# A change to a kernel

A Trainium2 kernel in raw Bass. Each change is traced through the code before it is run; then its result is given, and at the end why.

## The inputs

From the reference program:

~~~python
kernel_name = 'mk_metaformer_d1_conv_nchw256_cc0a94'
~~~

The reference program's inputs, by name, type and shape:

~~~text
x: float32 [8, 256, 64, 64]
L0_conv_dw_w: float32 [256, 1, 3, 3]
L0_conv_dw_b: float32 [256]
L0_conv_om_w: float32 [216, 256]
L0_conv_om_b: float32 [216]
L0_conv_vp_w: float32 [256, 256]
L0_conv_vp_b: float32 [256]
L0_conv_op_w: float32 [256, 256]
L0_conv_op_b: float32 [256]
L0_ffn_gate_w: float32 [256, 8]
L0_ffn_gate_b: float32 [8]
L0_ffn_w1: float32 [8, 256, 1024]
L0_ffn_b1: float32 [8, 1024]
L0_ffn_w2: float32 [8, 1024, 256]
L0_ffn_b2: float32 [8, 256]
~~~

## The kernel

This version passes the check below. Parts that the changes do not touch are left out, as marked.

~~~python
from contextlib import ExitStack
import concourse.bass as bass
from concourse import mybir
ALU = mybir.AluOpType
ACT = mybir.ActivationFunctionType
AX = mybir.AxisListType
F32 = mybir.dt.float32
BF16 = mybir.dt.bfloat16
F32R = mybir.dt.float32r
I32 = mybir.dt.int32
U32 = mybir.dt.uint32
P = 128
TM = 512
G, PT = 8, 9
HALO = 2
BH, BW = 6, 8
RH, RW = BH + 2 * HALO, BW + 2 * HALO
Q = RH * RW
NPOS = BH * BW
TAPS = 25
TAPP = 32
PARTS = 3
def conv_features(nc, x, dw_w, dw_b, om_w, om_b, vp_w, vp_b, ident_d, mean_d,
                  v_pad, om_raw, taps_t, routed_x, room, passed):
    B, C, HW = x.shape
    W = 64
    H = HW // W
    KC = C // P
    RC = 512 // W
    N = RC * W
    NCH = HW // N
    NT = N // P
    OM = om_w.shape[1]
    TG = NT * G
    TK = 3 * PT
    WP = W + 2 * HALO
    VR = v_pad.shape[1]
    ZB = 2048
    LR = HW // C // NCH
    XM = W // (C // H)
    PE_TAPS = (0, 1)
    DVE_TAPS = tuple(t for t in range(9) if t not in PE_TAPS)
    DWN = KC * len(DVE_TAPS)
    with ExitStack() as ctx:
        def sb(name, shape, dt=F32):
            return ctx.enter_context(nc.sbuf_tensor(name, shape, dt))
        def ps(name, shape):
            return ctx.enter_context(nc.psum_tensor(name, shape, F32))
        def sem(name):
            return ctx.enter_context(nc.semaphore(name))
        ident = sb("p1_ident", [P, P])
        mean_w = sb("mean_w", [P, P])
        ones = sb("ones", [P, P])
        ones_r = sb("ones_r", [P, P], F32R)
        dw_sb = sb("dw_sb", [P, KC, 9])
        dwb_sb = sb("dwb_sb", [P, KC])
        dwb_col = sb("dwb_col", [P, KC, P])
        dw_diag = sb("dw_diag", [P, len(PE_TAPS), KC, P])
        om_sb = sb("om_sb", [P, KC, OM])
        omb_sb = sb("omb_sb", [P, OM])
        omb_sum = sb("omb_sum", [P, OM])
        omb_row = sb("omb_row", [P, 2, OM], F32R)
        vp_sb = sb("vp_sb", [P, KC, C])
        vpb_bc = sb("vpb_bc", [P, C])
        X = sb("X", [P, 2, KC, N])
        SQ = sb("SQ", [P, KC, N])
        eps = sb("eps", [P, 1])
        minus = sb("minus", [P, 1])
        OVER = sb("OVER", [P, TG, 2 * PT])
        OUT = sb("OUT", [P, 2])
        STD = sb("STD", [P, NT])
        RSTD = sb("RSTD", [P, 2, NT])
        XL = sb("XL", [P, 2, KC, H + 2, W + 2])
        F = sb("F", [P, 2, KC, N])
        OMS = sb("OMS", [P, 2, NT, OM])
        VS = sb("VS", [P, 2, NT, C])
        TENT = sb("TENT", [P, 2, 3, TG, 2 * PT])
        MTX = sb("MTX", [P, TG, 3, PT])
        RM = sb("RM", [P, 3, TG, 3, PT])
        K = sb("K", [P, 2, TG, TAPP])
        KS = sb("KS", [P, KC, N])
        KB = sb("KB", [P, 2, PARTS, KC, N], BF16)
        zero = sb("zero", [P, ZB])
        psM = ps("psM", [P, N])
        psV = psM[:, :NT]
        psVal = ps("psVal", [P, NT, C])
        psO = ps("psO", [P, N])
        psK = ps("psK", [P, KC, N])
        psF = ps("psF", [P, KC, N])
        const_in, zeroed, prep = sem("const_in"), sem("zeroed"), sem("prep")
        x_in = [sem(f"x_in{i}") for i in range(2)]
        mean_done, sub_done, sq_done, var_done = sem("mean_done"), sem("sub_done"), sem("sq_done"), sem("var_done")
        std_done, rstd_done = sem("std_done"), sem("rstd_done")
        v_mm, v_ready, turned, xl_done = sem("v_mm"), sem("v_ready"), sem("turned"), sem("xl_done")
        v_st = [sem(f"v_st{i}") for i in range(2)]
        diag_mm, dw_step, om_mm, om_out = sem("diag_mm"), sem("dw_step"), sem("om_mm"), sem("om_out")
        om_st = [sem(f"om_st{i}") for i in range(2)]
        tent_step, tent_done, mtx_done, rm_done = sem("tent_step"), sem("tent_done"), sem("mtx_done"), sem("rm_done")
        k_clr, k_first, k_add, tr_mm = sem("k_clr"), sem("k_first"), sem("k_add"), sem("tr_mm")
        ks_high, rest, ks_mid, ks_ready = sem("ks_high"), sem("rest"), sem("ks_mid"), sem("ks_ready")
        ks_st = [sem(f"ks_st{i}") for i in range(2)]
        fill_st = sem("fill_st")
        block = ctx.enter_context(nc.Block())
        LOAD, NORM, VALUE, DIAG, CONV = -2, -1, 0, NCH - 1, NCH
        OFFSETS, WEIGHTS, SUMS, SPLIT, LOWEST = NCH + 1, NCH + 2, NCH + 3, NCH + 4, NCH + 5
        CONSTS, ZEROS = 16 * 9, 8
        def stage(i, e, s, lag):
            d, c = divmod(s - lag, NCH)
            if isinstance(i, int) and not 0 <= i + d < B:
                return []
            return [(i + d, c, (i + d) * NCH + c, (e + d) % 2)]
        def stream(eng, step):
            for s in range(LOAD, NCH):
                step(0, 0, s)
            for s in range(NCH):
                step(1, 1, s)
            with eng.Fori(1, B // 2 - 1) as j:
                for e in range(2):
                    for s in range(NCH):
                        step(2 * j + e, e, s)
            for i in range(B - 2, B + 2):
                for s in range(NCH):
                    step(i, i % 2, s)
        def reach(eng, which, count):
            if not isinstance(count, int) or count > 0:
                eng.wait_ge(which, count)
        def stores(n, c, each):
            return n * (each * NCH // 2) + each * (c // 2)
        @block.sync
        def _(sp):
            sp.wait_ge(zeroed, ZEROS)
            loads = [(ident[:], ident_d), (mean_w[:], mean_d),
                     (dw_sb[:], dw_w.rearrange("(h p) t -> p h t", p=P)), (dwb_sb[:], dw_b),
                     (om_sb[:], om_w.rearrange("(h p) o -> p h o", p=P)),
                     (vp_sb[:], vp_w.rearrange("(h p) o -> p h o", p=P)),
                     (omb_sb[0:1], om_b.partition_broadcast(1)), (omb_sb[32:33], om_b.partition_broadcast(1)),
                     (vpb_bc[:], vp_b.partition_broadcast(P))]
            for dst, src in loads:
                sp.dma_start(dst, src).then_inc(const_in, 16)
            def step(i, e, s):
                for n, c, q, par in stage(i, e, s, LOWEST):
                    sp.wait_ge(ks_ready, q + 1)
                    sp.dma_start(taps_t[n, :, :, N * c:N * (c + 1)].rearrange("r p w -> p r w"),
                                 KB[:, c % 2].rearrange("p r h w -> p (r h) w")).then_inc(ks_st[c % 2], 16)
                for n, c, q, par in stage(i, e, s, VALUE):
                    sp.wait_ge(v_ready, q + 1)
                    for r in range(2):
                        y = HALO + RC * c + r
                        sp.dma_start(
                            v_pad[n, y:y + 2 * NT - 1:2, HALO:HALO + W, :].rearrange("t w c -> w t c"),
                            VS[W * r:W * (r + 1), c % 2]).then_inc(v_st[c % 2], 16)
                for n, c, q, par in stage(i, e, s, OFFSETS):
                    sp.wait_ge(om_out, 2 * q + 2)
                    sp.dma_start(om_raw[n, NT * c:NT * (c + 1)].rearrange("t p o -> p t o"), OMS[:, c % 2]) \
                        .then_inc(om_st[c % 2], 16)
                for n, c, q, par in stage(i, e, s, LOAD):
                    reach(sp, turned, q - 1)
                    sp.dma_start(X[:, c % 2], x[n, :, N * c:N * (c + 1)].rearrange("(h p) w -> p h w", p=P)) \
# ... lines 159 to 165 left out
        def _(act):
# ... lines 167 to 184 left out
            def fill(n, c):
                if c < 2:
                    at, size = ((0, top), (VR * side - below, below))[c]
                    act.dma_start(vflat[n, at:at + size].rearrange("(p z) -> p z", p=P), zero[:, :size // P]) \
                        .then_inc(fill_st, 16)
                elif c == 2:
                    sides = vflat[n, 3 * side - HALO * C:3 * side - HALO * C + (H - 1) * side].rearrange(
                        "(y z) -> y z", z=side)[:, :2 * HALO * C]
                    act.dma_start(sides, zero[:H - 1, :2 * HALO * C]).then_inc(fill_st, 16)
                elif c < 3 + fills:
                    act.dma_start(xz[n, c - 3], zero[:]).then_inc(fill_st, 16)
            def offsets(i, e, s, r):
                for n, c, q, par in stage(i, e, s, OFFSETS):
                    if r == 0:
                        reach(act, mtx_done, q - 1)
                        reach(act, om_st[c % 2], stores(n, c, 16))
                    act.wait_ge(om_mm, 2 * q + r + 1)
                    nc.scalar.activation(OMS[:, c % 2, 2 * r:2 * r + 2].rearrange("p t o -> p (t o)"), psO[:, :2 * OM],
                                         ACT.Copy).then_inc(om_out, 1)
            def step(i, e, s):
                for n, c, q, par in stage(i, e, s, VALUE):
                    act.wait_ge(var_done, q + 1)
                    reach(act, rstd_done, q)
                    nc.scalar.activation(STD[:], psV, ACT.Sqrt, bias=eps[:]).then_inc(std_done, 1)
                    fill(n, c)
                for n, c, q, par in stage(i, e, s, WEIGHTS):
# ... lines 211 to 215 left out
                    nc.scalar.activation(tent[:, 1], off, ACT.Abs).then_inc(tent_step, 1)
                    nc.scalar.activation(tent[:, 0], off, ACT.Relu, scale=-1.0)
                    nc.scalar.activation(tent[:, 2], off, ACT.Relu)
                    act.wait_ge(tent_step, q + 1)
                    nc.scalar.activation(OVER[:], tent[:, 1], ACT.Relu, bias=minus[:], accum_out=OUT[:, c % 2:c % 2 + 1])
                    nc.scalar.activation(tent[:, 1], tent[:, 1], ACT.Identity, scale=-1.0, bias=1.0) \
                        .then_inc(tent_done, 1)
                offsets(i, e, s, 0)
# ... lines 224 to 383 left out
            def value(i, e, s, t):
                for n, c, q, par in stage(i, e, s, VALUE):
                    if t == 0:
                        dve.wait_ge(v_mm, q + 1)
                        dve.wait_ge(rstd_done, q + 1)
                        reach(dve, v_st[c % 2], stores(n, c, 32))
                    ins = nc.vector.scalar_tensor_tensor(VS[:, c % 2, t], psVal[:, t], RSTD[:, c % 2, t:t + 1],
                                                         vpb_bc[:], ALU.mult, ALU.add)
                    if t == NT - 1:
                        ins.then_inc(v_ready, 1)
            def add(i, e, s, m):
                for n, c, q, par in stage(i, e, s, SUMS):
                    j, k = divmod(m + 1, 3)
                    if m == 0:
                        dve.wait_ge(k_first, q + 1)
                        dve.wait_ge(rm_done, 3 * q + 3)
                    else:
                        dve.wait_ge(k_add, q * 8 + m)
                    at = 5 * k + j
                    kk = K[:, c % 2, :, at:at + 15].rearrange("p t (v u) -> p t u v", u=5)[:, :, 0:3]
                    nc.vector.tensor_tensor(kk, kk, RM[:, j, :, k].rearrange("p t (a b) -> p t a b", a=3),
                                            ALU.add).then_inc(k_add, 1)
# ... lines 406 to 438 left out
def deform(nc, x, op_w, op_b, select_d, v_pad, taps_t, x1, passed):
    B, C, HW = x.shape
    W = 64
    H = HW // W
    KC = C // P
    NBX = W // BW
    NBY = -(-H // BH)
    CG = C // G
    GH = G // KC
    APOS = 4
    AB = NPOS // APOS
    STRIP = 3
    LAST = H - BH * (NBY - 1)
    SELW = select_d.shape[1]
    TR = PARTS * TAPP
    XS = 4
    WP, VR = v_pad.shape[2], v_pad.shape[1]
    NM = BH * W
    strips = [range(y, min(y + STRIP, NBY)) for y in range(0, NBY, STRIP)]
    NS = len(strips)
    NU = NS * KC
    NBK = STRIP * NBX
    ROWS = KC * NBY
    assert NS % 2 == 0 and AB % 2 == 0 and ROWS % 2 == 0
    with ExitStack() as ctx:
        def sb(name, shape, dt=F32):
            return ctx.enter_context(nc.sbuf_tensor(name, shape, dt))
        def ps(name, shape):
            return ctx.enter_context(nc.psum_tensor(name, shape, F32))
        def sem(name):
            return ctx.enter_context(nc.semaphore(name))
        V = sb("V", [Q, 2, NBK, C])
        KT = sb("KT", [TR, 2, GH, STRIP * BH, W], BF16)
        A = sb("A", [Q, 2, GH, NBK, NPOS])
        D = sb("D", [P, 2, KC, STRIP * BH, W])
        XR = sb("XR", [P, XS, KC, NM])
        op_sb = sb("op_sb", [P, KC, C])
        opb_sb = sb("opb_sb", [P, KC])
        SELF = sb("SELF", [TR, SELW])
        SEL = sb("SEL", [TR, SELW], BF16)
        psA = ps("psA", [P, 4, 512])
        psD = ps("psD", [P, 2, 512])
        psP = ps("psP", [P, KC, 512])
        w_in, sel_done = sem("w_in"), sem("sel_done")
        v_in = [sem(f"v_in{i}") for i in range(2)]
# ... lines 484 to 491 left out
        V_IMG = [16 * RH * sum(len(strips[s]) for s in range(k, NS, 2)) for k in range(2)]
        KT_IMG = 16 * PARTS * NU // 2
        A_IMG = NU * AB
        def height(by):
            return BH if by < NBY - 1 else LAST
        def row_at(s, h, i):
            return KC * strips[s][0] + h * len(strips[s]) + i
        def rows_through(u):
            s, h = divmod(u, KC)
            return row_at(s, h, len(strips[s]))
        def share(s, i):
            k = len(strips[s])
            return range(AB * i // k, AB * (i + 1) // k)
        def images(eng, image):
            if B > 1:
                with eng.Fori(0, B - 1) as n:
                    image(n, False)
            image(B - 1, True)
# ... lines 510 to 514 left out
            def load_values(n, s):
                for i, by in enumerate(strips[s]):
                    for r in range(RH):
                        corner = v_pad[n, BH * by + r, 0, 0:1]
                        src = bass.AP(corner.tensor, corner.offset, [[C, RW], [BW * C, NBX], [1, C]])
                        sp.dma_start(V[r:r + RH * (RW - 1) + 1:RH, s % 2, NBX * i:NBX * (i + 1)], src) \
                            .then_inc(v_in[s % 2], 16)
            load_values(0, 0)
            load_values(0, 1)
            def image(n, last):
                for s in range(NS):
                    if s + 2 < NS or not last:
                        sp.wait_ge(d_mm, n * ROWS + rows_through(KC * s + KC - 1))
                        sp.sem_inc(passed, 1)
                        load_values(n + (s + 2) // NS, (s + 2) % NS)
# ... lines 530 to 533 left out
            def columns(ap, n, by):
                return ap[n, :, NM * by:NM * by + W * height(by)].rearrange("(h p) w -> p h w", p=P)
            with pool.Fori(0, B) as n:
                def load(by):
                    k = by % XS
                    pool.wait_ge(x1_st[k], n * (16 * uses[k]) + 16 * (by // XS))
                    pool.sem_inc(passed, 1)
                    pool.dma_start(XR[:, k, :, :W * height(by)], columns(x, n, by)).then_inc(xr_in[k], 16)
# ... lines 542 to 552 left out
        def blocks_at(s, b):
            py = b * APOS // BW
            return len(strips[s]) - (strips[s][-1] == NBY - 1 and py >= LAST)
# ... lines 556 to 570 left out
        def copy_outputs(eng, who, n, s, h, i):
            r = row_at(s, h, i)
            eng.wait_ge(d_mm, n * ROWS + r + 1)
            if h == 0:
                eng.wait_ge(p_mm, n * ROWS + (KC * strips[s - 2][-1] + KC if s >= 2 else 0))
            rows = height(strips[s][i])
            dst = D[:, s % 2, h, BH * i:BH * i + rows].rearrange("q y (b x) -> q y b x", b=NBX)
            src = psD[:, r % 2, :NPOS * NBX].rearrange("q (b y x) -> q y b x", b=NBX, y=BH)[:, :rows]
            if who:
                nc.vector.tensor_copy(dst, src).then_inc(d_out[1], 1)
            else:
                nc.scalar.activation(dst, src, ACT.Copy).then_inc(d_out[0], 1)
        def following(n, u, last):
            return [] if last and u + 1 == NU else [(n + (u + 1) // NU, (u + 1) % NU)]
        def copies(eng, who, n, s, h, i, last):
            if row_at(s, h, i) % 2 == who:
                copy_outputs(eng, who, n, s, h, i)
            for m, v in following(n, KC * s + h, last):
                for b in share(s, i):
                    if b % 2 == who:
                        copy_matrices(eng, who, m, v, b)
# ... lines 592 to 594 left out
            def load_taps(n, u):
                s, h = divmod(u, KC)
                c0 = NM * strips[s][0]
                size = W * sum(height(by) for by in strips[s])
                for r in range(PARTS):
                    act.dma_start(KT[TAPP * r:TAPP * (r + 1), u % 2].rearrange("p g y w -> p g (y w)")[:, :, :size],
                                  parts[n, r, h, :, :, c0:c0 + size]).then_inc(kt_in[u % 2], 16)
# ... lines 602 to 607 left out
            def image(n, last):
                for s in range(NS):
                    for h in range(KC):
                        u = KC * s + h
                        for i in range(len(strips[s])):
                            copies(act, 0, n, s, h, i, last)
                        if u + 3 < NU or not last:
                            act.wait_ge(a_mm, n * A_IMG + AB * (u + 2))
                            act.sem_inc(passed, 1)
                            load_taps(n + (u + 3) // NU, (u + 3) % NU)
# ... lines 618 to 624 left out
            def residual(n, by):
                k, size = by % XS, W * height(by)
                dve.wait_ge(xr_in[k], n * (16 * len(range(k, NBY, XS))) + 16 * (by // XS) + 16)
                for m in range(KC):
                    dve.wait_ge(p_mm, n * ROWS + KC * by + m + 1)
                    xs = XR[:, k, m, :size]
                    nc.vector.scalar_tensor_tensor(xs, psP[:, m, :size], opb_sb[:, m:m + 1], xs, ALU.add, ALU.add) \
                        .then_inc(res_done, 1)
            def image(n, last):
                for s in range(NS):
                    for h in range(KC):
                        for i in range(len(strips[s])):
                            copies(dve, 1, n, s, h, i, last)
                            if s and h == 0:
                                residual(n, strips[s - 1][i])
                    if s and len(strips[s - 1]) > len(strips[s]):
                        residual(n, strips[s - 1][-1])
                for by in strips[-1]:
                    residual(n, by)
            images(dve, image)
        @block.tensor
        def _(pe):
# ... lines 647 to 679 left out
            def project(n, s, i):
# ... lines 681 to 685 left out
                for m in range(KC):
                    pe.wait_ge(res_done, n * ROWS + max(KC * by + m - 1, 0))
                    for h in range(KC):
                        prod = nc.tensor.matmul(
                            psP[:, m, :size], op_sb[:, h, P * m:P * (m + 1)],
                            D[:, s % 2, h, BH * i:BH * i + height(by)].rearrange("p y w -> p (y w)"),
                            start=(h == 0), stop=(h == KC - 1))
                    prod.then_inc(p_mm, 1)
            for b in range(AB):
                matrices(0, 0, b)
# ... lines 696 to 710 left out
def resample(nc, x, op_w, op_b, ident_d, pix, geo, v_pad, om_raw, sampled, x1, flag):
    B, C, HW = x.shape
    W = 64
    KC = C // P
    TI = HW // P
    WP = v_pad.shape[2]
    CG = C // G
    NK = 4 * PT
    GO = 3 * PT
    TOP = float(W + 2)
    values = v_pad.rearrange("n y w (g c) -> (n y w g) c", g=G)
    om_t = om_raw.rearrange("n t p o -> (n t) p o")
    with ExitStack() as ctx:
        def sb(name, shape, dt=F32):
            return ctx.enter_context(nc.sbuf_tensor("f_" + name, shape, dt))
        def sem(name):
            return ctx.enter_context(nc.semaphore("f_" + name))
# ... lines 728 to 730 left out
        PIX = sb("PIX", [P, 2, PT])
        OMG = sb("OMG", [P, GO])
        GEO = sb("GEO", [P, 2])
        XY = sb("XY", [P, 2, PT])
        II = sb("II", [P, 2, PT], I32)
        FL = sb("FL", [P, 2, PT])
        OV = sb("OV", [P, 2, PT])
        FR = sb("FR", [P, 2, 2, PT])
        ROW = sb("ROW", [P, PT])
        IDX = sb("IDX", [P, 4, PT], U32)
        WC = sb("WC", [P, 4, PT])
        GV = sb("GV", [P, NK, CG])
        ACC = sb("ACC", [P, CG])
        ST = sb("ST", [P, C])
        SC = sb("SC", [P, KC, P])
        XR = sb("XR", [P, KC, P])
        psT = ctx.enter_context(nc.psum_tensor("f_psT", [P, KC, P], F32))
        psP = ctx.enter_context(nc.psum_tensor("f_psP", [P, KC, P], F32))
# ... lines 749 to 751 left out
        DS = 13
# ... lines 753 to 799 left out
        def _(dve):
            V = nc.vector
# ... lines 802 to 808 left out
                        def run(ins):
                            done[0] += 1
                            ins.then_inc(step, 1)
                            dve.wait_ge(step, k * DS + done[0])
# ... lines 813 to 861 left out
        def _(act):
            fast = act.value_load(flag, min_val=0, max_val=1)
            with act.If(fast < 1):
                with act.Fori(0, B * TI) as k:
                    act.wait_ge(turned, k + 1)
                    nc.scalar.activation(SC[:], psT[:], ACT.Copy).then_inc(copied, 1)
def route(nc, x1, gate_w, gate_b, cst, xe, CAP, NJ, tables, yrow, wgt, passed):
    B, C, HW = x1.shape
    E = gate_b.shape[0]
    KC = C // P
    N = 512
    NT = N // P
    NCH = HW // N
    NK = B * NCH
    NTOK = NK * NT
    KMAX = CAP // TM
    with ExitStack() as ctx:
        def sb(name, shape, dt=F32):
            return ctx.enter_context(nc.sbuf_tensor(name, shape, dt))
        def ps(name, shape):
            return ctx.enter_context(nc.psum_tensor(name, shape, F32))
        def sem(name):
            return ctx.enter_context(nc.semaphore(name))
# ... lines 885 to 897 left out
        XC = sb("XC", [P, 2, KC, N])
        ST = sb("ST", [P, NT, 6])
        MV = sb("MV", [P, NT, 2])
        STD = sb("p3_STD", [P, NT])
        RS = sb("RS", [P, 2, NT])
        NB = sb("NB", [P, 2, NT])
        XT = sb("XT", [P, 2, NT, C])
        LT = sb("LT", [P, NT, E])
        MX = sb("MX", [P, NT])
        EQ = sb("EQ", [P, NT, E])
        FI = sb("FI", [P, NT])
        OH = sb("OH", [P, NT + 1, E], BF16)
        PO = sb("PO", [P, NT, E])
        PB = sb("PB", [P, NT, E])
        POS = sb("POS", [P, NT])
        ROW = sb("ROW", [P, NT])
        KEEP = sb("KEEP", [P, NT])
        IDX = sb("IDX", [P, 2, NT], U32)
        cnt = sb("cnt", [P, E])
        LALL = sb("LALL", [P, NTOK, E])
        OHALL = sb("OHALL", [P, NTOK, E])
        PALL = sb("PALL", [P, NTOK])
        small = sb("small", [P, 8, E])
        CMP = sb("CMP", [P, E, KMAX])
        JC = sb("JC", [P, NJ, E])
        JT = sb("JT", [P, 4, NJ])
        W1 = sb("W1", [P, NTOK])
        psT = ps("psT", [P, 2, 2, 2, C])
        psG = ps("psG", [P, 2, NT, 512 // NT])
        psC = ps("psC", [P, NT + 1, E])
        c_in, zeroed = sem("c_in"), sem("p3_zeroed")
        x_in = [sem(f"p3_x_in{i}") for i in range(2)]
# ... lines 930 to 938 left out
        NC_IN = 16 * (len(consts) + len(rows) + 1)
        DCH = 13
        def chunks(eng, front, back):
            front(0, 0)
            if B > 1:
                with eng.Fori(0, B - 1) as n:
                    for c in range(NCH):
                        front(n + (c + 1) // NCH, (c + 1) % NCH)
                        back(n, c)
            for c in range(NCH):
                if c + 1 < NCH:
                    front(B - 1, c + 1)
                back(B - 1, c)
        @block.sync
        def _(sp):
            for dst, src in consts:
                sp.dma_start(dst[:], src).then_inc(c_in, 16)
            for dst, src in rows:
                sp.dma_start(dst[:], src.partition_broadcast(P)).then_inc(c_in, 16)
            sp.dma_start(gw[:], gate_w.rearrange("(h p) e -> p h e", p=P)).then_inc(c_in, 16)
            with sp.Fori(0, B) as n:
                for c in range(NCH):
                    sp.wait_ge(g_mm, n * NCH + max(c - 1, 0))
                    sp.dma_start(XC[:, c % 2], x1[n, :, N * c:N * (c + 1)].rearrange("(h p) w -> p h w", p=P)) \
                        .then_inc(x_in[c % 2], 16)
# ... lines 964 to 985 left out
            def count(n, c):
                pe.wait_ge(oh_done, n * NCH + c + 1)
                nc.tensor.matmul(psC[:], tri[:], OH[:], start=True, stop=True)
                for t in range(NT):
                    last = nc.tensor.matmul(psC[:, t + 1:], ones_b[:],
                                            OH[:, t:t + 1].broadcast_to([P, NT - t, E]),
                                            start=False, stop=True, skip_group_check=True)
                last.then_inc(c_mm, 1)
            chunks(pe, turn, count)
        @block.scalar
        def _(act):
            act.wait_ge(zeroed, 5)
            with act.Fori(0, B) as n:
                for c in range(NCH):
                    act.wait_ge(mv_done, n * (NT * NCH) + NT * (c + 1))
                    nc.scalar.activation(STD[:], MV[:, :, 1], ACT.Sqrt, bias=eps[:]).then_inc(std_done, 1)
                    act.wait_ge(nb_done, n * NCH + c + 1)
                    act.wait_ge(sc_st[c % 2], n * (16 * NT * NCH // 2) + 16 * NT * (c // 2))
                    for t in range(NT):
                        nc.scalar.activation(XT[:, c % 2, t], psT[:, c % 2, t // 2, t % 2], ACT.Identity,
                                             bias=NB[:, c % 2, t:t + 1], scale=RS[:, c % 2, t:t + 1]) \
                            .then_inc(xt_done, 1)
            act.wait_ge(fin, 2)
# ... lines 1009 to 1028 left out
        def _(dve):
            dve.wait_ge(c_in, NC_IN)
            dve.wait_ge(zeroed, 5)
            def over(ap, k):
                return ap.unsqueeze(1).broadcast_to([P, k, E])
            def per(ap, k):
                return ap.unsqueeze(2).broadcast_to([P, k, E])
            V = nc.vector
            V.tensor_copy(tri[:], trif[:]).then_inc(gw_done, 1)
            dve.wait_ge(gw_mm, 1)
            for h in range(KC):
                V.scalar_tensor_tensor(gw[:, h], psC[:, 0], -1.0 / C, gw[:, h], ALU.mult, ALU.add).then_inc(gw_done, 1)
            def statistics(n, c):
                dve.wait_ge(t_mm, n * NCH + c + 1)
                for t in range(NT):
                    V.bn_stats(ST[:, t], psT[:, c % 2, t // 2, t % 2]).then_inc(st_done, 1)
                    yield
                dve.wait_ge(st_done, n * (NT * NCH) + NT * (c + 1))
                dve.sem_inc(passed, 1)
                for t in range(NT):
                    V.bn_aggr(MV[:, t], ST[:, t]).then_inc(mv_done, 1)
            def scales(n, c):
                dve.wait_ge(std_done, n * NCH + c + 1)
                dve.wait_ge(xt_done, n * (NT * NCH) + NT * max(c - 1, 0))
                V.reciprocal(RS[:, c % 2], STD[:]).then_inc(rs_done, 1)
                dve.wait_ge(rs_done, n * NCH + c + 1)
                V.scalar_tensor_tensor(NB[:, c % 2], MV[:, :, 0], -1.0, RS[:, c % 2], ALU.mult, ALU.mult) \
                    .then_inc(nb_done, 1)
            def places(n, c, between, beside):
                base = n * (DCH * NCH) + DCH * c
                done = [0]
                def step(ins):
                    done[0] += 1
                    ins.then_inc(pos_step, 1)
                    if done[0] < 6:
                        next(between, None)
                    dve.wait_ge(pos_step, base + done[0])
                dve.wait_ge(rs_done, n * NCH + c + 1)
                dve.wait_ge(g_mm, n * NCH + c + 1)
                tiles = bass.ds(n * (NT * NCH) + NT * c, NT)
                step(V.tensor_tensor(LT[:], psG[:, c % 2, :, :E], per(RS[:, c % 2], NT), ALU.mult))
                step(V.tensor_tensor(LT[:], LT[:], over(gb[:], NT), ALU.add))
                V.tensor_copy(LALL[:, tiles], LT[:])
                step(V.tensor_reduce(MX[:], LT[:], AX.X, ALU.max))
                step(V.tensor_tensor(EQ[:], LT[:], per(MX[:], NT), ALU.is_equal))
                step(V.tensor_tensor(EQ[:], EQ[:], over(rank[:], NT), ALU.mult))
                step(V.tensor_reduce(FI[:], EQ[:], AX.X, ALU.max))
                V.tensor_tensor(OH[:, :NT], EQ[:], per(FI[:], NT), ALU.is_equal).then_inc(oh_done, 1)
                for _ in between:
                    pass
                dve.wait_ge(oh_done, n * NCH + c + 1)
                V.tensor_copy(OHALL[:, tiles], OH[:, :NT])
                step(V.tensor_tensor(PB[:], OH[:, :NT], over(ebase[:], NT), ALU.mult))
                V.tensor_reduce(ROW[:], PB[:], AX.X, ALU.add)
                dve.wait_ge(c_mm, n * NCH + c + 1)
                step(V.tensor_tensor(PO[:], psC[:, :NT], over(cnt[:], NT), ALU.add))
                step(V.tensor_tensor(PO[:], PO[:], OH[:, :NT], ALU.mult))
                V.tensor_tensor(cnt[:], cnt[:], psC[:, NT], ALU.add)
                step(V.tensor_reduce(POS[:], PO[:], AX.X, ALU.add))
                beside()
                V.tensor_copy(PALL[:, tiles], POS[:])
                V.tensor_scalar(KEEP[:], POS[:], float(CAP), None, ALU.is_lt)
                step(V.tensor_tensor(ROW[:], ROW[:], own[:, tiles], ALU.subtract))
                step(V.tensor_tensor(ROW[:], ROW[:], POS[:], ALU.add))
                step(V.tensor_tensor(ROW[:], ROW[:], KEEP[:], ALU.mult))
                assert done[0] == DCH
                dve.wait_ge(sc_st[c % 2], n * (16 * NT * NCH // 2) + 16 * NT * (c // 2))
                V.tensor_tensor(IDX[:, c % 2], ROW[:], own[:, tiles], ALU.add).then_inc(idx_done, 1)
            def image(n, last):
                for c in range(NCH):
                    following = [] if last and c + 1 == NCH else [(n + (c + 1) // NCH, (c + 1) % NCH)]
                    between = iter(())
                    for at in following:
                        between = statistics(*at)
                    places(n, c, between, lambda: [scales(*at) for at in following])
            for _ in statistics(0, 0):
                pass
            scales(0, 0)
            if B > 1:
                with dve.Fori(0, B - 1) as n:
                    image(n, False)
            image(B - 1, True)
            dve.wait_ge(idx_done, NK)
            done = [0]
            def last(ins):
                done[0] += 1
                ins.then_inc(fin, 1)
                dve.wait_ge(fin, done[0])
            last(V.tensor_reduce(W1[:], LALL[:], AX.X, ALU.max))
            last(V.tensor_tensor(LALL[:], LALL[:], per(W1[:], NTOK), ALU.subtract))
            kept, ntile, first, end = small[:, 0], small[:, 1], small[:, 2], small[:, 3]
            last(V.tensor_scalar(kept, cnt[:], float(CAP), None, ALU.min))
            last(V.tensor_tensor(CMP[:], kept.unsqueeze(2).broadcast_to([P, E, KMAX]),
                                 steps[:].unsqueeze(1).broadcast_to([P, E, KMAX]), ALU.is_gt))
            last(V.tensor_reduce(ntile, CMP[:], AX.X, ALU.add))
            last(V.memset(first, 0.0))
            for e in range(1, E):
                last(V.tensor_tensor(first[:, e:e + 1], first[:, e - 1:e], ntile[:, e - 1:e], ALU.add))
            last(V.tensor_tensor(end, first, ntile, ALU.add))
            last(V.tensor_tensor(JC[:], jota[:].unsqueeze(2).broadcast_to([P, NJ, E]), over(end, NJ), ALU.is_ge))
            last(V.tensor_reduce(JT[:, 0], JC[:], AX.X, ALU.add))
            last(V.tensor_tensor(JC[:], JC[:], over(ntile, NJ), ALU.mult))
            last(V.tensor_reduce(JT[:, 1], JC[:], AX.X, ALU.add))
            last(V.tensor_tensor(JT[:, 1], jota[:], JT[:, 1], ALU.subtract))
            last(V.tensor_scalar(JT[:, 0], JT[:, 0], float(E - 1), None, ALU.min))
            last(V.tensor_scalar(JT[:, 1], JT[:, 1], float(KMAX - 1), float(TM), ALU.min, ALU.mult))
            last(V.scalar_tensor_tensor(JT[:, 2], JT[:, 0], float(CAP), JT[:, 1], ALU.mult, ALU.add))
            last(V.tensor_copy(tables[:, 0], JT[0:1, 0]))
            last(V.tensor_copy(tables[:, 1], JT[0:1, 2]))
            last(V.tensor_tensor(OHALL[:], OHALL[:], over(first, NTOK), ALU.mult))
            last(V.tensor_reduce(own[:], OHALL[:], AX.X, ALU.add))
            last(V.scalar_tensor_tensor(own[:], own[:], float(TM), PALL[:], ALU.mult, ALU.add))
            last(V.tensor_scalar(PALL[:], PALL[:], float(CAP), None, ALU.is_lt))
            last(V.tensor_tensor(yrow[:], own[:], PALL[:], ALU.mult))
            dve.wait_ge(fin_act, 1)
            last(V.tensor_reduce(W1[:], LALL[:], AX.X, ALU.add))
            last(V.reciprocal(W1[:], W1[:]))
            last(V.tensor_tensor(wgt[:], W1[:], PALL[:], ALU.mult))
def experts(nc, xe, w1, b1, w2, b2, ident_d, ye, CAP, NJ, tables, room, passed):
    E, C, FF = w1.shape
    KC = C // P
    FC = FF // P
    NT = TM // P
    HB = 4
    assert NJ % 2 == 1
    with ExitStack() as ctx:
        def sb(name, shape, dt=F32):
            return ctx.enter_context(nc.sbuf_tensor(name, shape, dt))
        def ps(name, shape):
            return ctx.enter_context(nc.psum_tensor(name, shape, F32))
        def sem(name):
            return ctx.enter_context(nc.semaphore(name))
        ident = sb("p4_ident", [P, P])
        W1 = sb("w1_sb", [P, 2, KC, FF])
        W2 = sb("w2_sb", [P, 2, FC, C])
        W1S = sb("w1_split", [P, 2, 2, KC, FF], F32R)
        W2S = sb("w2_split", [P, 2, 2, FC, C], F32R)
        B1 = sb("b1_sb", [P, 2, FC])
        B2 = sb("b2_sb", [P, 2, C])
        XR = sb("p4_XR", [P, 2, NT, C])
        XS = sb("x_split", [P, 2, KC, TM], F32R)
        HM = sb("HM", [P, HB, TM])
        HS = sb("h_split", [P, 2, FC, TM], F32R)
        Y = sb("Y", [P, 2, NT, C])
        ABS = sb("ABS", [P, NT, C])
        ASUM = sb("ASUM", [P, 1])
        psT = ps("p4_psT", [P, KC, TM])
        psH = ps("psH", [P, 2, TM])
        psY = ps("psY", [P, NT, 512])
        id_in, zeroed = sem("id_in"), sem("p4_zeroed")
        w_in = [sem(f"p4_w_in{i}") for i in range(2)]
        b_in = [sem(f"p4_b_in{i}") for i in range(2)]
        x_in = [sem(f"p4_x_in{i}") for i in range(2)]
        y_st = [sem(f"y_st{i}") for i in range(2)]
        t_mm, x_high, x_low, w_high, w_low, h_mm, h_out, h_high, h_low, y_mm, y_out, abs_out, sum_done = (
            sem(n) for n in ("p4_t_mm", "x_high", "x_low", "w_high", "w_low", "h_mm", "h_out", "h_high",
                             "h_low", "y_mm", "y_out", "abs_out", "sum_done"))
        block = ctx.enter_context(nc.Block())
        def tiles(eng, tile):
            with eng.Fori(0, (NJ - 1) // 2) as i:
                tile(2 * i, 0, i, False)
                tile(2 * i + 1, 1, i, False)
            tile(NJ - 1, 0, (NJ - 1) // 2, True)
        @block.sync
        def _(sp):
            sp.dma_start(ident[:], ident_d).then_inc(id_in, 16)
            def load(j, s, before):
                expert = sp.value_load(tables[0:1, 0, bass.ds(j, 1)], min_val=0, max_val=E - 1)
                row = sp.value_load(tables[0:1, 1, bass.ds(j, 1)], min_val=0, max_val=E * CAP - TM)
                if before is not None:
                    sp.wait_ge(t_mm, before)
                    sp.sem_inc(passed, 1)
                sp.dma_start(XR[:, s], xe[bass.ds(row, TM), :].rearrange("(t p) c -> p t c", p=P)) \
                    .then_inc(x_in[s], 16)
                if before is not None:
                    sp.wait_ge(w_low, 2 * before)
                    sp.sem_inc(passed, 1)
                sp.dma_start(W1[:, s], w1[bass.ds(expert, 1)].rearrange("e (h p) f -> p (e h) f", p=P)) \
                    .then_inc(w_in[s], 16)
                sp.dma_start(W2[:, s], w2[bass.ds(expert, 1)].rearrange("e (m p) c -> p (e m) c", p=P)) \
                    .then_inc(w_in[s], 16)
                if before is not None:
                    sp.wait_ge(y_out, before)
                    sp.sem_inc(passed, 1)
                sp.dma_start(B1[:, s], b1[bass.ds(expert, 1)].rearrange("e p m -> p (e m)")).then_inc(b_in[s], 16)
                sp.dma_start(B2[:, s], b2[bass.ds(expert, 1)].rearrange("e c -> (e c)").partition_broadcast(P)) \
                    .then_inc(b_in[s], 16)
            for s in range(2):
                load(s, s, None)
            with sp.Fori(0, (NJ - 3) // 2) as i:
                for s in range(2):
                    load(2 * i + s + 2, s, 2 * i + s + 1)
            load(NJ - 1, 0, NJ - 2)
        @block.gpsimd
        def _(pool):
            nc.gpsimd.memset(room[:, 0:1], 0.0).then_inc(zeroed, 1)
            nc.gpsimd.memset(Y[:, 1], 0.0).then_inc(zeroed, 1)
            pool.wait_ge(zeroed, 2)
            def add_sum(j):
                pool.wait_ge(abs_out, j + 1)
                pool.wait_ge(sum_done, j)
                nc.gpsimd.tensor_tensor(room[:, 0:1], room[:, 0:1], ASUM[:], ALU.add).then_inc(sum_done, 1)
            def tile(j, s, i, last):
                pool.wait_ge(y_out, j + 1)
                pool.dma_start(ye[bass.ds(j * TM, TM), :].rearrange("(t p) c -> p t c", p=P), Y[:, s]) \
                    .then_inc(y_st[s], 16)
                add_sum(j)
            tiles(pool, tile)
            add_sum(NJ)
            for s in range(2):
                pool.wait_ge(y_st[s], 16 * ((NJ + 1 - s) // 2))
        @block.tensor
        def _(pe):
            def product(out, a, b, start, stop):
                nc.tensor.matmul(out, a[0], b[0], start=start, stop=False)
                nc.tensor.matmul(out, a[0], b[1], start=False, stop=False)
                return nc.tensor.matmul(out, a[1], b[0], start=False, stop=stop)
            def turn(j, s, i):
                pe.wait_ge(x_in[s], i * 16 + 16)
                pe.wait_ge(x_low, j)
                for h in range(KC):
                    for t in range(NT):
                        last = nc.tensor.transpose(psT[:, h, P * t:P * (t + 1)],
                                                   XR[:, s, t, P * h:P * (h + 1)], ident[:])
                last.then_inc(t_mm, 1)
            def hidden(j, s):
                for done, count in ((x_high, j + 1), (x_low, j + 1), (w_high, 2 * j + 1), (w_low, 2 * j + 1)):
                    pe.wait_ge(done, count)
                for m in range(FC):
                    pe.wait_ge(h_out, j * FC + max(m - 1, 0))
                    for h in range(KC):
                        prod = product(psH[:, m % 2], [W1S[:, s, k, h, P * m:P * (m + 1)] for k in range(2)],
                                       [XS[:, k, h] for k in range(2)], h == 0, h == KC - 1)
                    prod.then_inc(h_mm, 1)
            def output(j, s):
                pe.wait_ge(w_high, 2 * j + 2)
                pe.wait_ge(w_low, 2 * j + 2)
                pe.wait_ge(y_out, j)
                for m in range(FC):
                    pe.wait_ge(h_high, j * FC + m + 1)
                    pe.wait_ge(h_low, j * FC + m + 1)
                    for t in range(NT):
                        prod = product(psY[:, t, :C], [HS[:, k, m, P * t:P * (t + 1)] for k in range(2)],
                                       [W2S[:, s, k, m] for k in range(2)], m == 0, m == FC - 1)
                prod.then_inc(y_mm, 1)
            pe.wait_ge(id_in, 16)
            turn(0, 0, 0)
            def tile(j, s, i, last):
                hidden(j, s)
                if not last:
                    turn(j + 1, 1 - s, i + s)
                output(j, s)
            tiles(pe, tile)
        @block.scalar
        def _(act):
            def columns(j):
                act.wait_ge(t_mm, j + 1)
                act.wait_ge(h_mm, j * FC)
                nc.scalar.activation(XS[:, 0], psT[:], ACT.Copy).then_inc(x_high, 1)
            def absolute(j, s):
                act.wait_ge(y_out, j)
                act.wait_ge(sum_done, j)
                nc.scalar.activation(ABS[:], Y[:, s], ACT.Abs, accum_out=ASUM[:]).then_inc(abs_out, 1)
            def high_hidden(j, m):
                act.wait_ge(h_out, j * FC + m + 1)
                nc.scalar.activation(HS[:, 0, m], HM[:, m % HB], ACT.Copy).then_inc(h_high, 1)
            def high_weights(j, s, i):
                act.wait_ge(w_in[s], i * 32 + 32)
                for w, parts in ((W1, W1S), (W2, W2S)):
                    nc.scalar.activation(parts[:, s, 0], w[:, s], ACT.Copy).then_inc(w_high, 1)
            act.wait_ge(zeroed, 2)
            columns(0)
            high_weights(0, 0, 0)
            def tile(j, s, i, last):
                act.wait_ge(b_in[s], i * 32 + 32)
                act.wait_ge(y_mm, j)
                for m in range(FC):
                    act.wait_ge(h_mm, j * FC + m + 1)
                    act.wait_ge(h_low, j * FC + max(m - HB + 1, 0))
                    nc.scalar.activation(HM[:, m % HB], psH[:, m % 2], ACT.Relu, bias=B1[:, s, m:m + 1]) \
                        .then_inc(h_out, 1)
                    if m == 0:
                        absolute(j, 1 - s)
                    else:
                        high_hidden(j, m - 1)
                high_hidden(j, FC - 1)
                if not last:
                    columns(j + 1)
                    high_weights(j + 1, 1 - s, i + s)
            tiles(act, tile)
            absolute(NJ, 0)
        @block.vector
        def _(dve):
            def low(part, whole, high):
                return nc.vector.tensor_tensor(part, whole, high, ALU.subtract)
            def low_columns(j):
                dve.wait_ge(x_high, j + 1)
                low(XS[:, 1], psT[:], XS[:, 0]).then_inc(x_low, 1)
            def low_weights(j, s, i):
                for k, (w, parts) in enumerate(((W1, W1S), (W2, W2S))):
                    dve.wait_ge(w_in[s], i * 32 + 32)
                    dve.wait_ge(w_high, 2 * j + k + 1)
                    low(parts[:, s, 1], w[:, s], parts[:, s, 0]).then_inc(w_low, 1)
            low_columns(0)
            low_weights(0, 0, 0)
            def tile(j, s, i, last):
                dve.wait_ge(y_mm, j)
                for m in range(FC):
                    dve.wait_ge(h_high, j * FC + m + 1)
                    low(HS[:, 1, m], HM[:, m % HB], HS[:, 0, m]).then_inc(h_low, 1)
                if not last:
                    low_columns(j + 1)
                    low_weights(j + 1, 1 - s, i + s)
                dve.wait_ge(y_mm, j + 1)
                dve.wait_ge(b_in[s], i * 32 + 32)
                dve.wait_ge(y_st[s], i * 16)
                dve.wait_ge(abs_out, j + 1)
                nc.vector.tensor_tensor(Y[:, s], psY[:, :, :C], B2[:, s].unsqueeze(1).broadcast_to([P, NT, C]), ALU.add) \
                    .then_inc(y_out, 1)
            tiles(dve, tile)
def all_partitions(nc, ident_d, values, flag, op, limit, compare, tag):
    with ExitStack() as ctx:
        ident = ctx.enter_context(nc.sbuf_tensor(f"{tag}_ident", [P, P], F32))
        red = ctx.enter_context(nc.sbuf_tensor(f"{tag}_red", [1, 2], F32))
        row = ctx.enter_context(nc.psum_tensor(f"{tag}_row", [P, P], F32))
        id_in, step = (ctx.enter_context(nc.semaphore(f"{tag}_{n}")) for n in ("in", "step"))
        block = ctx.enter_context(nc.Block())
        @block.sync
        def _(sp):
            sp.dma_start(ident[:], ident_d).then_inc(id_in, 16)
        @block.tensor
        def _(pe):
            pe.wait_ge(id_in, 16)
            nc.tensor.transpose(row[0:1], values, ident[:]).then_inc(step, 1)
        @block.vector
        def _(dve):
            dve.wait_ge(step, 1)
            nc.vector.tensor_reduce(red[:, 0:1], row[0:1], AX.X, op).then_inc(step, 1)
            dve.wait_ge(step, 2)
            nc.vector.tensor_scalar(red[:, 1:2], red[:, 0:1], limit, None, compare).then_inc(step, 1)
            dve.wait_ge(step, 3)
            nc.vector.tensor_copy(flag, red[:, 1:2]).then_inc(step, 1)
            dve.wait_ge(step, 4)
def combine(nc, x1, ye, ident_d, out, yrow, wgt, flag, passed, HUGE=3.4028234663852886e38):
    B, C, HW = x1.shape
    KC = C // P
    N = 512
    NT = N // P
    NCH = HW // N
    with ExitStack() as ctx:
        def sb(name, shape, dt=F32):
            return ctx.enter_context(nc.sbuf_tensor(name, shape, dt))
        def ps(name, shape):
            return ctx.enter_context(nc.psum_tensor(name, shape, F32))
        def sem(name):
            return ctx.enter_context(nc.semaphore(name))
        ident = sb("p5_ident", [P, P])
        YG = sb("YG", [P, 4, NT, C])
        XC = sb("p5_XC", [P, 4, KC, N])
        PART = sb("PART", [P, 2, NT, C])
        TEST = sb("TEST", [P, NT, C])
        IDX = sb("p5_IDX", [P, 4, NT], U32)
        WS = sb("WS", [P, 4, NT])
        psT = ps("p5_psT", [P, 2, KC, N])
        id_in = sem("p5_id_in")
        g_in = [sem(f"g_in{i}") for i in range(4)]
        x_in = [sem(f"p5_x_in{i}") for i in range(4)]
        o_st = [sem(f"o_st{i}") for i in range(4)]
        pick, scaled, clean, t_mm, added, fix = (sem(n) for n in ("pick", "scaled", "clean", "p5_t_mm", "added", "fix"))
        block = ctx.enter_context(nc.Block())
        assert NCH % 4 == 0
        QS = NCH // 4
        @block.sync
        def _(sp):
            sp.dma_start(ident[:], ident_d).then_inc(id_in, 16)
            with sp.Fori(0, B) as n:
                for c in range(NCH):
                    sp.wait_ge(o_st[c % 4], n * (16 * QS) + 16 * (c // 4))
                    sp.dma_start(XC[:, c % 4], x1[n, :, N * c:N * (c + 1)].rearrange("(h p) w -> p h w", p=P)) \
                        .then_inc(x_in[c % 4], 16)
        @block.gpsimd
        def _(pool):
            with pool.Fori(0, B) as n:
                for c in range(NCH):
                    pool.wait_ge(pick, n * NCH + c + 1)
                    pool.wait_ge(t_mm, n * NCH + max(c - 3, 0))
                    pool.sem_inc(passed, 1)
                    for t in range(NT):
                        pool.indirect_dma_start(
                            out=YG[:, c % 4, t], out_offset=None, in_=ye,
                            in_offset=bass.IndirectOffsetOnAxis(ap=IDX[:, c % 4, t:t + 1], axis=0)) \
                            .then_inc(g_in[c % 4], 16)
        def store(act, n, c):
            act.wait_ge(added, n * NCH + c + 1)
            act.dma_start(out[n, :, N * c:N * (c + 1)].rearrange("(h p) w -> p h w", p=P), XC[:, c % 4]) \
                .then_inc(o_st[c % 4], 16)
        @block.scalar
        def _(act):
            with act.Fori(0, B) as n:
                for c in range(NCH):
                    act.wait_ge(g_in[c % 4], n * (16 * NT * QS) + 16 * NT * (c // 4 + 1))
                    for t in range(NT):
                        last = nc.scalar.activation(YG[:, c % 4, t], YG[:, c % 4, t], ACT.Copy,
                                                    scale=WS[:, c % 4, t:t + 1])
                    last.then_inc(scaled, 1)
                    if c >= 1:
                        store(act, n, c - 1)
                store(act, n, NCH - 1)
            for s in range(4):
                act.wait_ge(o_st[s], 16 * QS * B)
        @block.tensor
        def _(pe):
            pe.wait_ge(id_in, 16)
            with pe.Fori(0, B) as n:
                for c in range(NCH):
                    pe.wait_ge(clean, n * NCH + c + 1)
                    pe.wait_ge(added, n * NCH + max(c - 1, 0))
                    for h in range(KC):
                        for t in range(NT):
                            last = nc.tensor.transpose(psT[:, c % 2, h, P * t:P * (t + 1)],
                                                       YG[:, c % 4, t, P * h:P * (h + 1)], ident[:])
                    last.then_inc(t_mm, 1)
        @block.vector
        def _(dve):
            V = nc.vector
            finite = dve.value_load(flag, min_val=0, max_val=1)
            def choose(n, c):
                dve.wait_ge(scaled, n * NCH + max(c - 3, 0))
                tiles = bass.ds(n * (NT * NCH) + NT * c, NT)
                V.tensor_copy(WS[:, c % 4], wgt[:, tiles])
                V.tensor_copy(IDX[:, c % 4], yrow[:, tiles]).then_inc(pick, 1)
# ... lines 1460 to 1470 left out
                        def step(ins):
                            done[0] += 1
                            ins.then_inc(fix, 1)
                            dve.wait_ge(fix, n * (10 * NCH) + 10 * c + done[0])
# ... lines 1475 to 1487 left out
def metaformer_layer(nc, x, dw_w, dw_b, om_w, om_b, vp_w, vp_b, op_w, op_b, gate_w, gate_b, w1, b1, w2, b2,
                     cst, out):
    B, C, HW = x.shape
    W = 64
    H = HW // W
    T = B * HW
    E = w1.shape[0]
    CAP = -(-5 * T // (4 * E))
    NJ = T // TM + E - 1
    OM = om_w.shape[1]
    rows = BH * -(-H // BH) + 2 * HALO
    assert CAP % TM == 0 and T % TM == 0
    def dram(name, shape, dt=F32):
        return nc.dram_tensor(name, shape, dt, kind="Internal").ap()
# ... lines 1502 to 1506 left out
    xe = dram("xe", (E * CAP + T, C))
    ye = dram("ye", (NJ * TM, C))
    with ExitStack() as ctx:
        def sb(name, shape, dt=F32):
            return ctx.enter_context(nc.sbuf_tensor(name, shape, dt))
        passed = ctx.enter_context(nc.semaphore("passed"))
# ... lines 1513 to 1527 left out
def constants(np, B, H, W, C, E):
    T = B * H * W
# ... lines 1530 to 1543 left out
    made = {
        "ident": np.eye(P), "mean": np.full((P, P), 1 / C), "select": select, "pix": pix,
        "geo": geo.reshape(-1, 2), "tri": np.triu(np.ones((P, P)), 1), "own": E * cap + np.arange(T // P)[None] * P + p[:, None],
        "rank": E - np.arange(E), "ebase": np.arange(E) * cap, "steps": np.arange(cap // TM) * TM,
        "jota": np.arange(T // TM + E - 1),
    }
    return {k: v.astype(np.float32) for k, v in made.items()}
def kernel(**inputs):
# ... lines 1552 to 1556 left out
    B, C, H, W = a["x"].shape
    E, _, FF = a["L0_ffn_w1"].shape
# ... lines 1559 to 1570 left out
    aps = {k: nc.dram_tensor(k, v.shape, F32, kind="ExternalInput").ap() for k, v in arrays.items()}
    out = nc.dram_tensor("out_0", (B, C, H * W), F32, kind="ExternalOutput").ap()
# ... lines 1573 to 1576 left out
~~~

## The check

Each version is built for the chip and then run in the instruction-level simulator with its race detector on. The run must end, and the outputs must be finite and agree with the reference within bounds. A version can fail by a data race, a semaphore race, a deadlock, NaN or inf, wrong values, a read of memory that it has not written, or a refusal by the build. The simulator fills memory that was never written with NaN and refuses most reads of bytes that still belong to an earlier tile. The race detector takes semaphore waits and drains, with what follows from them, as order. Queue order serves between TensorE's matmuls and transposes, except in the row-tile case below; on another engine it does not order a compute instruction's write after an earlier compute instruction's read, whatever the distance. It also counts as data races, when nothing orders them, two engines on one PSUM bank and 32-partition quadrant, reads included; two matmuls from different row tiles of one tiling mode into one bank and quadrant; and two Pool instructions in which different Q7 cores both read or both write the same 16 partitions, the cores being counted from each operand's start partition. A wait on an engine's compute instruction covers its earlier compute instructions. Most reads of SBUF or PSUM bytes last written under another tensor's name are refused, padding included.

## Change 1, to the kernel above

~~~diff
--- before.py
+++ after.py
@@ -10,7 +10,7 @@
 I32 = mybir.dt.int32
 U32 = mybir.dt.uint32
 P = 128
-TM = 512
+TM = 256
 G, PT = 8, 9
 HALO = 2
 BH, BW = 6, 8
~~~

### Trace

1. The diff has one hunk: the module constant `TM` goes from 512 to 256. It touches `KMAX` and `NJ`; in `route` the tensors `CMP`, `JC`, `JT` and the scale factors; in `constants` the arrays `steps` and `jota`; in `experts` `NT`, `XR`, `XS`, `HM`, `HS`, `Y`, `ABS` and the PSUM tensors `psT`, `psH`, `psY`; in `metaformer_layer` the asserts and the size of `ye`.

2. Do the asserts hold? `CAP % TM == 0 and T % TM == 0`: a multiple of 512 is a multiple of 256. `NJ = T // TM + E - 1` must be odd. T//256 is twice T//512, hence even, so E must be even. The old version needed T//512 + E - 1 odd. HW is a multiple of 2048, since `combine` asserts `NCH % 4 == 0` with N = 512. So T//512 is a multiple of 4, E is even, and the new NJ is odd. This closes.

3. Are the routing tables consistent? `steps` becomes `arange(cap // TM) * TM`, with KMAX entries. `ntile` counts steps below `kept`, which gives ceil(kept/256). `JT[:, 1]` is capped at KMAX-1 and multiplied by `float(TM)`. The row start is expert*CAP + 256*k, at most E*CAP - 256, and `value_load` has `max_val=E * CAP - TM`. The sum of ceilings is at most T/256 + E - 1 = NJ. `own` is `first`*256 + position, which matches `ye` at `j * TM`. The values agree.

4. Does space fail? `CMP` and `JC` about double in `route`, while in `experts` `XR`, `XS`, `HM`, `HS`, `Y` and `ABS` halve. The growth is small beside `XC` and `XT`, and the total cannot be formed with lines left out.

5. Shapes in `experts`, with NT = 256 // 128 = 2 and KC = 2 for C = 256 as the kernel name suggests. `XR[:, s]` is [128, 2, C], and the load of 256 rows viewed as `(t p) c` fits. `turn` fills `psT[:, h, P * t:P * (t + 1)]` for t = 0, 1, so every column that `columns` reads is written. The `psY[:, t, :C]` slices keep a 512-word stride, one bank each. `Y[:, 1]` is still zeroed before `absolute(0, 1)` reads it. No unwritten read appears.

6. PSUM banks. A bank is 2 KiB, or 512 fp32 per partition. Before, `psH` [P, 2, 512] took 4 KiB, so `psH[:, 0]` and `psH[:, 1]` lay in two banks. Now `psH` [P, 2, 256] takes 2 * 256 * 4 = 2048 bytes. `psT` is now KC*256*4 = 2048 bytes for KC = 2. With bank-aligned placement both halves of `psH` share one bank. Does anything keep the matmuls of one half apart from the reads of the other?

7. The PE side in `hidden` is `pe.wait_ge(h_out, j * FC + max(m - 1, 0))`, then `product(psH[:, m % 2], ...)`, then `h_mm` +1. The ACT side is `act.wait_ge(h_mm, j * FC + m + 1)`, then a Relu from `psH[:, m % 2]`, with `h_out` +1.
 - j = 0, m = 0: PE waits for 0, writes words 0..255, and `h_mm` becomes 1. ACT may then read them.
 - j = 0, m = 1: PE waits `h_out >= 0`, already true, and writes words 256..511. ACT's Relu for m = 0 waited only for `h_mm >= 1`, and its `h_out` increment is not awaited. TensorE write and ScalarE read are unordered.
 - m = 2: PE waits `h_out >= 1`, which covers the Relu of m = 0 but not that of m = 1.
 - m = FC-1: PE waits for FC-2, so the Relu of FC-2 is still unordered.

8. Do the byte ranges save it? They are disjoint, but the Trainium skill's PSUM page counts a collision by bank and 32-partition quadrant, disjoint columns included. Both accesses span all 128 partitions, so all four quadrants are shared. The check counts that as a data race. No other wait on PE within the m loop concerns `h_out`; the four waits at the head of `hidden` are met once per tile.

9. Does the shared bank also harm accumulation? `start=True` for m = 1 clears the bank's written bits, but the m = 0 group had already received its last product in queue order. Data stay, so sums are unharmed. The other bank users: `psT` is written by `turn` after `x_low >= j`, copied by ACT after `t_mm`, then read by DVE after `x_high`. That chain is serial and unaffected.

10. Weighing. The counts in `tiles`, `load` and the stores depend on NJ and FC and stay balanced, so no deadlock appears. The earlier phases contain only correct table changes. The fault met first is the PE write to one half of `psH` against the ACT read of the other in one bank, on the first expert tile and independent of schedule given FC of at least 2. The forecast is a data race by PSUM bank conflict.

Verdict before the run: it fails with a data race (chance of passing: 4 in 100).

### Result

The version failed with a data race.

~~~text
PsumBankConflict: PSUM bank conflict (core 0): Activation READ(psH) and the earlier PE WRITE(psH) both use PSUM bank 1, partitions 0-31, and nothing orders them: the earlier instruction is PE instruction #13493 and engine Activation is only synchronized with PE instructions through #13487.
Prior Instruction I-18913 :  PE Matmult out=[dt.float32@psH_set+256:[[512, 128], [1, 256]]] in=[dt.float32r@x_split_set+256:[[1024, 128], [1, 256]], dt.float32r@w1_split_set+3200:[[8192, 128], [1, 128]]] start_tensor_calc=False stop_tensor_calc=True tile_size=(128, 128) tile_position=(0, 0)  update:S[h_mm]++1
Current Instruction I-19373 : ACT Activation wait:S[h_low]>=R[Activation_tmp_19367] out=[dt.float32@HM_set:[[1024, 128], [1, 256]]] in=[dt.float32@psH_set:[[512, 128], [1, 256]], dt.float32@b1_sb_set:[[16, 128], [1, 1]], 1, 0] func=ActivationFunctionType.Relu  update:S[h_out]++1
~~~

## Trying a fix

Step 7 found this fault. The write at `psH_set+256`, PE #13493, is the last `m = 1` product; the Activation read at `psH_set` is the Relu of `m = 0`, covered through #13487, six products earlier. Each half needs its own bank, as `psY` has.

~~~diff
--- before.py
+++ after.py
@@ -1174,5 +1174,5 @@
         ASUM = sb("ASUM", [P, 1])
         psT = ps("p4_psT", [P, KC, TM])
-        psH = ps("psH", [P, 2, TM])
+        psH = ps("psH", [P, 2, 512])
         psY = ps("psY", [P, NT, 512])
         id_in, zeroed = sem("id_in"), sem("p4_zeroed")
@@ -1258,5 +1258,5 @@
                     pe.wait_ge(h_out, j * FC + max(m - 1, 0))
                     for h in range(KC):
-                        prod = product(psH[:, m % 2], [W1S[:, s, k, h, P * m:P * (m + 1)] for k in range(2)],
+                        prod = product(psH[:, m % 2, :TM], [W1S[:, s, k, h, P * m:P * (m + 1)] for k in range(2)],
                                        [XS[:, k, h] for k in range(2)], h == 0, h == KC - 1)
                     prod.then_inc(h_mm, 1)
@@ -1306,5 +1306,5 @@
                     act.wait_ge(h_mm, j * FC + m + 1)
                     act.wait_ge(h_low, j * FC + max(m - HB + 1, 0))
-                    nc.scalar.activation(HM[:, m % HB], psH[:, m % 2], ACT.Relu, bias=B1[:, s, m:m + 1]) \
+                    nc.scalar.activation(HM[:, m % HB], psH[:, m % 2, :TM], ACT.Relu, bias=B1[:, s, m:m + 1]) \
                         .then_inc(h_out, 1)
                     if m == 0:
~~~

The halves of `psH` now start 512 words apart, in two banks, and the existing `h_out` wait guards reuse of each half. With KC = 2 the phase needs one bank for `psT`, two for `psH` and two for `psY`, five of eight. Both accesses stay 256 words wide, and no count changes. `psT` is handed over serially through `t_mm`, `x_high` and `x_low`. The remaining risk is a later fault in phases not yet reached, which seems small. Chance of passing: 92 in 100.

The patched version passed the check.

The pass confirms that the bank conflict is gone and that no later fault shows in the check; the patched version was not run on a chip. The patch cures the fault: the two halves lie in different banks, `TM = 256` stays, and no wait is added, so PE may still write one half while ACT reads the other. It gives up only the smaller `psH`, half of which now goes unused. The printed code shows no other place to mend.

## Why change 1 failed

The deciding rule, from the check and the Trainium skill's PSUM page, is that two engines collide by bank and 32-partition quadrant, not by bytes. At `TM = 512` the line `psH = ps("psH", [P, 2, TM])` gave each half its own bank, and nothing else kept the PE write of one half apart from the ACT read of the other. By that page a chip can be harmed too: where the two accesses meet in time, it raises `PSUM_COLLISION`, the run ends with status 1004, and the reader mostly gets wrong data.

The trace in hindsight. The forecast was right. Steps 6, 7 and 8 decided it, and they hold: 2048 bytes for both halves, a PE wait that leaves the previous half's Relu unordered, and the bank rule applied to disjoint words.

Step 5 took KC = 2 from the kernel name; the message confirms it through the row strides 1024 = 2 * 2 * 256 and 8192 = 2 * 2 * 2 * 1024. Step 10 needed FC of at least 2; the bias stride 16 = 2 * FC gives FC = 8. The space doubt of step 4, left open because lines are omitted, is settled by the patched version, which keeps the SBUF sizes of change 1 and was built. Its pass also supports steps 2, 3 and 5 in the simulator. The trace named no second fault, and none showed.

To carry over. When a constant that sizes a double-buffered PSUM tensor shrinks, recompute the bytes of each half against the 2 KiB bank, and if two halves share a bank and a 32-partition quadrant, check that waits order every engine's access to one half against the other engine's access to the other.
